# A change to a kernel

A Trainium2 kernel in raw Bass. Each change is traced through the code before it is run; then its result is given, and at the end why.

## The inputs

The reference program's inputs, by name, type and shape:

~~~text
x: float32 [3125, 256]
src: int32 [53125]
dst: int32 [53125]
L0_gnn_w: float32 [1]
L0_gnn_W1: float32 [64, 256]
L0_gnn_W2: float32 [32, 64]
L0_gnn_W3: float32 [256, 32]
L0_mix_Wq: float32 [256, 256]
L0_mix_Wkv: float32 [512, 256]
L0_mix_Wproj: float32 [256, 256]
L0_mix_bproj: float32 [256]
L0_ffn_router_w: float32 [8, 256]
L0_ffn_w1: float32 [8, 256, 256]
L0_ffn_b1: float32 [8, 256]
L0_ffn_w2: float32 [8, 256, 256]
L0_ffn_b2: float32 [8, 256]
~~~

## The kernel

This version passes the check below. Parts that the changes do not touch are left out, as marked.

~~~python
from contextlib import ExitStack
import concourse.bass as bass
import concourse.mybir as mybir
from concourse.alu_op_type import AluOpType as ALU
F32, F16, BF16 = mybir.dt.float32, mybir.dt.float16, mybir.dt.bfloat16
I32, U32 = mybir.dt.int32, mybir.dt.uint32
ACT = mybir.ActivationFunctionType
AX_X = mybir.AxisListType.X
N, D = 3125, 256
NE = 53125
TP = 125
NT = N // TP
J = 5
G = NT // J
EC = NE // TP
P = 128
BT = 18
ST = NT * BT
H1, H2 = 64, 32
NX = 8
HD = 32
EPS = 1e-5
PU = 5
BATCHES = EC // PU
OB = 4
HALF = (EC + 1) // 2
MAGIC = 12582912.0
CA, CB = 3 * TP, 2 * TP
SPAN = [(0, CA), (CA, CA + CB)]
NOWHERE = 600.0
SPILL_BANKS = [(0, 7), (7, 13), (13, 19), (19, 25)]
assert EC % PU == 0 and BATCHES % OB == 1 and NT % 2 == 1 and ST <= 512
def build(nc, a, out):
    ztab = nc.dram_tensor("ztab", (N, 3 * H1), BF16, kind="Internal").ap()
    with ExitStack() as ctx:
        def sb(name, shape, dt=F32):
            return ctx.enter_context(nc.sbuf_tensor(name, shape, dt))
        def sem(name):
            return ctx.enter_context(nc.semaphore(name))
        bank = [ctx.enter_context(nc.psum_tensor(f"bank{i}", [P, 512], F32)) for i in range(8)]
        m0, m1, h0, h1, y0, y1, agg_ps, lg_ps = bank
        yslot = [b[0:TP, 0:D] for b in (y0, y1)]
        hbank = (m0, m1, h0)
        c0, c1 = h1, lg_ps
        by_token = [c0[0:TP, 0:D], c0[0:TP, D:2 * D], c1[0:TP, 0:D], c1[0:TP, D:2 * D], c0[0:TP, 0:D]]
        xb = sb("xb", [TP, NT, D])
        z = sb("z", [TP, NT, H1])
        class Region:
            def __init__(self, name, words):
                self.t, self.at, self.words = sb(name, [P, words]), 0, words
            def restart(self):
                self.at = 0
                return self
            def take(self, rows, n, dt=F32):
                words = n if dt in (F32, I32) else (n + 1) // 2
                v = self.t[0:rows, self.at:self.at + words]
                self.at += words
                assert self.at <= self.words
                return v if dt == F32 else v.bitcast(dt)[:, 0:n]
        r = Region("region_xn", NT * D)
        xnT_all = r.take(P, NT * 2 * TP)
        r.restart()
        tT = r.take(P, 2 * J * TP).rearrange("p (k n) -> p k n", k=2)
        hT = r.take(P, 4 * J * TP).rearrange("p (s f n) -> p s f n", s=2, f=2)
        h1T = r.take(H1, J * TP)
        h2T = r.take(H2, J * TP)
        combT = r.take(NX, J * TP)
        r = Region("region_buckets", NT * EC + 1)
        flat_boh = r.take(TP, NT * EC, F16)
        flat_cnt = r.take(TP, NT * EC, F16)
        boh = flat_boh.rearrange("p (b c) -> p b c", b=NT)
        cnt = flat_cnt.rearrange("p (b c) -> p b c", b=NT)
        r.restart()
        moh = r.take(TP, OB * PU * ST, F16).rearrange("p (b u n) -> p b u n", b=OB, u=PU)
        eqh = r.take(TP, OB * P * PU, F16).rearrange("p (b n u) -> p b n u", b=OB, u=PU)
        soh1 = r.take(TP, OB * P * PU, F16).rearrange("p (b u n) -> p b u n", b=OB, u=PU)
        soh2 = r.take(TP, OB * P * PU, F16).rearrange("p (b n u) -> p b n u", b=OB, u=PU)
        r.restart()
        x2 = r.take(TP, J * D).rearrange("p (j d) -> p j d", j=J)
        tk = r.take(TP, J * D).rearrange("p (j d) -> p j d", j=J)
        acc = r.take(TP, J * D).rearrange("p (j d) -> p j d", j=J)
        mctx = r.take(P, 2 * P).rearrange("p (c n) -> p c n", c=2)
        eq = r.take(P, 4 * TP).rearrange("p (s n) -> p s n", s=2)
        qp = r.take(P, 4 * TP).rearrange("p (s n) -> p s n", s=2)
        den = r.take(P, 4 * TP).rearrange("p (s n) -> p s n", s=2)
        qn = r.take(P, 4 * TP).rearrange("p (s n) -> p s n", s=2)
        hs = r.take(TP, J * H1).rearrange("p (j h) -> p j h", j=J)
        noh = r.take(P, 2 * TP * BT, BF16).rearrange("p (s n c) -> p s n c", s=2, c=BT)
        r = Region("region_rows", J * BT * 3 * H1 // 2)
        prod = r.take(TP, NT * HALF).rearrange("p (b c) -> p b c", b=NT)
        xn = r.take(TP, 2 * D).rearrange("p (s d) -> p s d", s=2)
        kb = r.take(TP, 2 * D).rearrange("p (s d) -> p s d", s=2)
        vb = r.take(TP, 2 * D).rearrange("p (s d) -> p s d", s=2)
        ek = r.take(TP, 2 * D).rearrange("p (s d) -> p s d", s=2)
        r.restart()
        spill_rows = r.take(TP, 3 * H1, BF16).rearrange("p (s h) -> p s h", s=3)
        spill_rhs = r.take(TP, 3 * NT * H1, BF16).rearrange("p (s b h) -> p s b h", s=3, b=NT)
        spill_oh = r.take(TP, TP, BF16)
        spill_in = r.take(TP, NT, BF16)
        spill_dst = r.take(TP, 1, I32)
        r.restart()
        rows = r.take(P, J * BT * 3 * H1, BF16).rearrange("p (r s h) -> p r s h", r=J * BT, s=3)
        r = Region("region_w1", NX * 2 * D)
        zparts = r.take(TP, NT * 3 * H1, BF16).rearrange("p (t s h) -> p t s h", t=NT, s=3)
        zrest = r.take(TP, NT * H1).rearrange("p (t h) -> p t h", t=NT)
        r.restart()
        w1 = r.take(P, NX * 2 * D).rearrange("p (e k f) -> p e k f", e=NX, k=2)
        r = Region("region_w2", NX * 2 * D)
        src = r.take(TP, EC, I32)
        dst = r.take(TP, EC, I32)
        rnd = r.take(TP, EC)
        tile_of = r.take(TP, EC, F16)
        local = r.take(TP, EC)
        val1 = r.take(TP, EC)
# ... lines 115 to 117 left out
        place_row = r.take(TP, EC, F16)
        spilled = r.take(TP, EC)
        place_col = odd
        spill_tile = pos
        r.restart()
        w2 = r.take(P, NX * 2 * D).rearrange("p (e k f) -> p e k f", e=NX, k=2)
        xnT = sb("xnT", [P, 2, 2, TP])
        wq = sb("wq", [P, 2, D])
        wkv = sb("wkv", [P, 2, 2 * D])
        wp = sb("wp", [P, 2, D])
        w1g = sb("w1g", [P, 2, H1])
        w2g = sb("w2g", [H1, H2])
        w3g = sb("w3g", [H2, D])
        rw = sb("rw", [P, 2, NX])
        b1 = sb("b1", [P, NX, 2])
        b2 = sb("b2", [NX, D])
        bp = sb("bp", [1, D])
        wself = sb("wself", [TP, 1])
        ident = sb("ident", [P, P])
        before = sb("before", [TP, TP])
        ones = sb("ones", [TP, TP])
        same_head = sb("same_head", [P, P])
        zeros = sb("zeros", [P, 512], BF16)
# ... lines 141 to 171 left out
        ex = sb("ex", [TP, J, NX])
        exs = sb("exs", [TP, J])
        pw = sb("pw", [TP, J, 2])
        pws = sb("pws", [TP, J])
        pick = sb("pick", [TP, 2, J, NX])
        comb = sb("comb", [TP, J, NX])
        edges_in, gnn_in, mix_in, ffn_in, wx_in = map(sem, ("edges_in", "gnn_in", "mix_in", "ffn_in", "wx_in"))
        x_in = [sem(f"x_in{g}") for g in range(G)]
        pool_set, pool_step, dve_step, act_step = map(sem, ("pool_set", "pool_step", "dve_step", "act_step"))
        stats_done, std_done, shift_done, xn_done = map(sem, ("stats_done", "std_done", "shift_done", "xn_done"))
        t1_ready, t1_copied, z_ready, z_copied = map(sem, ("t1_ready", "t1_copied", "z_ready", "z_copied"))
        zpart0_done, zrest_done, zpart1_done, zparts_done, ztab_stored = map(sem, (
            "zpart0_done", "zrest_done", "zpart1_done", "zparts_done", "ztab_stored"))
        counts_ready, totals_ready, eqh_ready, moh_ready, oh_ready, oh2_ready, oh_used, placed, slots_done = map(sem, (
            "counts_ready", "totals_ready", "eqh_ready", "moh_ready", "oh_ready", "oh2_ready", "oh_used", "placed", "slots_done"))
        spill_known, spill_landed, spill_ready, spill_summed, spill_total, spill_added, values_free = map(sem, (
            "spill_known", "spill_landed", "spill_ready", "spill_summed", "spill_total", "spill_added",
            "values_free"))
        spill_step, stats2_done = map(sem, ("spill_step", "stats2_done"))
        xnT_kept, xn_added, kv_ready, kv_read, ek_done, k_done, ctx_used = map(sem, (
            "xnT_kept", "xn_added", "kv_ready", "kv_read", "ek_done", "k_done", "ctx_used"))
        ctx_ready, ctx_masked, mout_ready, mout_done = map(sem, (
            "ctx_ready", "ctx_masked", "mout_ready", "mout_done"))
        q_ready, eq_done, qp_done, den_ready, den_read, den_inv, qn_done, mix_ready, mix_added = map(sem, (
            "q_ready", "eq_done", "qp_done", "den_ready", "den_read", "den_inv", "qn_done", "mix_ready",
            "mix_added"))
        landed = [sem(f"landed{j}") for j in range(J)]
        noh_ready, bucket_used = map(sem, ("noh_ready", "bucket_used"))
        hs_done, g1_ready, g1_done, g2_ready, g2_done, g3_ready, x2_done = map(sem, (
            "hs_done", "g1_ready", "g1_done", "g2_ready", "g2_done", "g3_ready", "x2_done"))
        var2_done, std2_done, tk_done, t3_ready, tT_done = map(sem, (
            "var2_done", "std2_done", "tk_done", "t3_ready", "tT_done"))
        lg_ready, top_done, ex_done, comb_done, ct_ready, ct_done, b2_ready, acc_set = map(sem, (
            "lg_ready", "top_done", "ex_done", "comb_done", "ct_ready", "ct_done", "b2_ready", "acc_set"))
        h_ready, h_done, y_ready, y_read, stored = map(sem, ("h_ready", "h_done", "y_ready", "y_read", "stored"))
        dst_copied = sem("dst_copied")
        passed = sem("passed")
        def tile(x, t):
            return x[:, bass.ds(t, 1), :].rearrange("p a d -> p (a d)")
        def columns(v, n, w):
            return v[:, bass.ds(n * PU, PU)].rearrange("p (a u) -> p a u", a=1).to_broadcast([TP, w, PU])
        block = ctx.enter_context(nc.Block())
        @block.sync
        def _(sp):
            sp.sem_inc(stored, 16)
            sp.dma_start(src, a["src"].rearrange("(p c) -> p c", p=TP)).then_inc(edges_in, 16)
            sp.dma_start(dst, a["dst"].rearrange("(p c) -> p c", p=TP)).then_inc(edges_in, 16)
            for g in range(G):
                sp.dma_start(xb[:, g * J:(g + 1) * J, :],
                             a["x"].rearrange("(g t p) d -> g p t d", p=TP, g=G)[g]).then_inc(x_in[g], 16)
            sp.dma_start(w1g[:], a["W1T"].rearrange("(k p) h -> p k h", p=P)).then_inc(gnn_in, 16)
            sp.dma_start(wself[:], a["w"].rearrange("(a b) -> a b", a=1).to_broadcast([TP, 1])).then_inc(gnn_in, 16)
            sp.dma_start(w2g[:], a["W2T"]).then_inc(gnn_in, 16)
            sp.dma_start(w3g[:], a["W3T"]).then_inc(gnn_in, 16)
            sp.dma_start(wkv[:], a["WkvT"].rearrange("(k p) h -> p k h", p=P)).then_inc(mix_in, 16)
            sp.dma_start(wq[:], a["WqT"].rearrange("(k p) h -> p k h", p=P)).then_inc(mix_in, 16)
            sp.dma_start(wp[:], a["WpT"].rearrange("(k p) h -> p k h", p=P)).then_inc(mix_in, 16)
            sp.dma_start(bp[:], a["bp"].rearrange("(a d) -> a d", a=1)).then_inc(mix_in, 16)
            sp.dma_start(rw[:], a["rT"].rearrange("(k p) h -> p k h", p=P)).then_inc(ffn_in, 16)
            sp.dma_start(b1[:], a["b1T"].rearrange("p (e k) -> p e k", e=NX)).then_inc(ffn_in, 16)
            sp.dma_start(b2[:], a["b2"]).then_inc(ffn_in, 16)
            sp.wait_ge(zparts_done, 1)
            sp.dma_start(ztab.rearrange("(t p) h -> p t h", p=TP),
                         zparts.rearrange("p t s h -> p t (s h)")).then_inc(ztab_stored, 16)
            sp.wait_ge(ztab_stored, 16)
            sp.dma_start(w1, a["w1"].rearrange("e (k p) f -> p e k f", p=P)).then_inc(wx_in, 16)
            sp.wait_ge(values_free, 1)
            sp.dma_start(w2, a["w2"].rearrange("e (k p) f -> p e k f", p=P)).then_inc(wx_in, 16)
            with sp.Fori(0, G) as i:
                sp.wait_ge(y_read, (i + 1) * NX * J + 2)
                sp.dma_start(out.rearrange("(g j p) d -> g p j d", p=TP, j=J)[bass.ds(i, 1), :, :, :]
                             .rearrange("g p j d -> p (g j) d"), acc).then_inc(stored, 16)
                sp.wait_ge(stored, (i + 2) * 16)
                sp.sem_inc(passed, 1)
        @block.gpsimd
        def _(pool):
            nc.gpsimd.memset(ident[:], 0.0).then_inc(pool_step, 1)
            nc.gpsimd.memset(before[:], 1.0).then_inc(pool_step, 1)
            nc.gpsimd.memset(same_head[:], 1.0).then_inc(pool_step, 1)
# ... lines 251 to 276 left out
            def attention_in(t, s):
                pool.wait_ge(xn_done, t + 1)
                pool.sem_inc(passed, 1)
                nc.gpsimd.tensor_tensor(tile(xb, t), tile(xb, t), xn[:, s, :], ALU.add).then_inc(xn_added, 1)
                pool.wait_ge(t1_copied, t + 3)
                nc.gpsimd.tensor_copy(xnT_all[:, bass.ds(t * (2 * TP), 2 * TP)],
                                      xnT[:, s, :, :].rearrange("p k n -> p (k n)")).then_inc(xnT_kept, 1)
                pool.wait_ge(ek_done, t + 1)
                nc.gpsimd.tensor_tensor(kb[:, s, :], kb[:, s, :], ek[:, s, :], ALU.add).then_inc(k_done, 1)
# ... lines 286 to 289 left out
            def second_value(n, b):
                pool.wait_ge(eqh_ready, n + 1)
                pool.sem_inc(passed, 1)
                nc.gpsimd.tensor_tensor(soh2[:, b, :, :], eqh[:, b, :, :], columns(val2, n, P), ALU.mult
                                        ).then_inc(oh2_ready, 1)
# ... lines 295 to 326 left out
        def _(act):
# ... lines 328 to 331 left out
            def normalize(t, s):
                act.wait_ge(xn_added, t + 1)
                nc.scalar.activation(xn[:, s, :], tile(xb, t), ACT.Identity, scale=rstd[:, bass.ds(t, 1)],
                                     bias=shift[:, bass.ds(t, 1)]).then_inc(xn_done, 1)
            def copy_transposed(t, s):
                act.wait_ge(t1_ready, t + 1)
                act.wait_ge(kv_ready, t + 1)
                act.wait_ge(xnT_kept, t + 1)
                nc.scalar.copy(xnT[:, s, :, :], (m0, m1)[s][:, 0:CB].rearrange("p (k n) -> p k n", k=2)
                               ).then_inc(t1_copied, 1)
            def copy_z(t, s):
                act.wait_ge(z_ready, t + 1)
                nc.scalar.copy(tile(z, t), (h0, h1)[s][0:TP, 0:H1]).then_inc(z_copied, 1)
            def k_and_v(t, s):
                kv = (y0, y1)[s]
# ... lines 347 to 349 left out
                nc.scalar.activation(kb[:, s, :], kv[0:TP, 0:D], ACT.Relu)
                nc.scalar.copy(vb[:, s, :], kv[0:TP, D:2 * D]).then_inc(kv_read, 1)
                act.wait_ge(act_step, t + 1)
                nc.scalar.activation(ek[:, s, :], ek[:, s, :], ACT.Exp, scale=-1.0).then_inc(ek_done, 1)
# ... lines 354 to 359 left out
            def step(t, s):
                copy_transposed(t + 1, 1 - s)
                normalize(t + 2, s)
                copy_z(t, s)
                k_and_v(t, s)
# ... lines 365 to 373 left out
            act.wait_ge(z_copied, NT + 2)
            nc.scalar.copy(zparts[:, :, 0, :], z[:]).then_inc(zpart0_done, 1)
            def first_value(n, b):
                act.wait_ge(eqh_ready, n + 1)
                for u in range(PU):
                    last = nc.scalar.activation(soh1[:, b, u, :], eqh[:, b, :, u], ACT.Copy,
                                                scale=val1[:, bass.ds(n * PU + u, 1)])
                last.then_inc(oh_ready, 1)
            with act.Fori(0, BATCHES // OB // 2) as i:
                for b in range(OB):
                    first_value(i * OB + b, b)
            act.wait_ge(zrest_done, 1)
            nc.scalar.copy(zparts[:, :, 1, :], zrest).then_inc(zpart1_done, 1)
            with act.Fori(BATCHES // OB // 2, BATCHES // OB) as i:
                for b in range(OB):
                    first_value(i * OB + b, b)
            first_value(BATCHES - 1, 0)
            for c in range(2):
                act.wait_ge(mout_ready, c + 1)
                nc.scalar.copy(mout[:, c, :], (m0, m1)[c][:, 0:D]).then_inc(mout_done, 1)
            def q_half(t, s):
                act.wait_ge(q_ready, t + 1)
                act.wait_ge(qp_done, t + 1)
                nc.scalar.activation(eq[:, s, :], (m0, m1)[s][:, 0:CB], ACT.Relu, scale=-1.0).then_inc(act_step, 1)
                act.wait_ge(act_step, t + (NT + 1))
                nc.scalar.activation(eq[:, s, :], eq[:, s, :], ACT.Exp, scale=-1.0).then_inc(eq_done, 1)
            with act.Fori(0, NT // 2) as i:
                for s in range(2):
                    q_half(i * 2 + s, s)
            q_half(NT - 1, 0)
            def relu_g1(g):
                act.wait_ge(g1_ready, g + 1)
                nc.scalar.activation(h1T[:, 0:CA], c0[0:H1, 0:CA], ACT.Relu)
                nc.scalar.activation(h1T[:, CA:CA + CB], c1[0:H1, 0:CB], ACT.Relu).then_inc(g1_done, 1)
            def relu_g2(g):
                act.wait_ge(g2_ready, g + 1)
                nc.scalar.activation(h2T[:, 0:CA], c0[0:H2, 0:CA], ACT.Relu)
                nc.scalar.activation(h2T[:, CA:CA + CB], c1[0:H2, 0:CB], ACT.Relu).then_inc(g2_done, 1)
            def token_scale(g):
                act.wait_ge(var2_done, g + 1)
                nc.scalar.activation(std2[:], mv2[:, :, 1], ACT.Sqrt, bias=epsc[:]).then_inc(std2_done, 1)
            def copy_tokens(g):
                for k, (pa, pb) in enumerate(((c0, c1), (y0, y1))):
                    act.wait_ge(t3_ready, g * 2 + (k + 1))
                    nc.scalar.copy(tT[:, k, 0:CA], pa[:, 0:CA])
                    last = nc.scalar.copy(tT[:, k, CA:CA + CB], pb[:, 0:CB])
                last.then_inc(tT_done, 1)
            relu_g1(0)
            relu_g2(0)
            token_scale(0)
            copy_tokens(0)
            def group(i, following):
                def gelu(e):
                    act.wait_ge(y_ready, i * (NX * J) + max(e, 1) * J)
                    for f in range(2):
                        for v, (lo, hi) in enumerate(SPAN):
                            n = 4 * e + 2 * f + v
                            act.wait_ge(h_ready, i * (4 * NX) + (n + 1))
                            nc.scalar.activation(hT[:, e % 2, f, lo:hi], hbank[n % 3][:, 0:hi - lo], ACT.Gelu,
                                                 bias=b1[:, e, f:f + 1]).then_inc(h_done, 1)
                act.wait_ge(top_done, i + 1)
                nc.scalar.activation(ex[:], ex[:], ACT.Exp).then_inc(ex_done, 1)
                gelu(0)
                gelu(1)
                act.wait_ge(ct_ready, i + 1)
                nc.scalar.copy(combT[:, 0:CA], c0[0:NX, 0:CA])
                nc.scalar.copy(combT[:, CA:CA + CB], c1[0:NX, 0:CB]).then_inc(ct_done, 1)
                for e in range(2, NX):
                    gelu(e)
                    if following is not None and e == 6:
                        relu_g1(following)
                        relu_g2(following)
                if following is not None:
                    token_scale(following)
                    copy_tokens(following)
            with act.Fori(0, G - 1) as i:
# ... lines 450 to 452 left out
        def _(dve):
            step = [0]
            def link(ins):
                step[0] += 1
                ins.then_inc(dve_step, 1)
                dve.wait_ge(dve_step, step[0])
            dve.wait_ge(edges_in, 32)
            link(nc.vector.tensor_scalar(rnd, src, 1.0 / TP, 0.5 / TP - 0.5, ALU.mult, ALU.add))
            link(nc.vector.tensor_scalar(tile_of, rnd, MAGIC, -MAGIC, ALU.add, ALU.add))
# ... lines 462 to 485 left out
            nc.vector.tensor_tensor(edges_of[:, 1:NT], end[:, 1:NT], end[:, 0:NT - 1],
                                    ALU.subtract).then_inc(counts_ready, 1)
            dve.wait_ge(totals_ready, 1)
            above, total = agg_ps[0:TP, 0:NT], agg_ps[0:TP, NT:2 * NT]
# ... lines 490 to 522 left out
            dve.wait_ge(zpart0_done, 1)
            nc.vector.tensor_tensor(zrest, z[:], zparts[:, :, 0, :], ALU.subtract).then_inc(zrest_done, 1)
            with dve.Fori(5, 12) as i:
                for b in range(OB):
                    place(i * OB + b, b)
            dve.wait_ge(gnn_in, 64)
            nc.vector.tensor_scalar(z[:], z[:], wself[:, 0:1], None, ALU.mult)
            dve.wait_ge(zpart1_done, 1)
            nc.vector.tensor_tensor(zparts[:, :, 2, :], zrest, zparts[:, :, 1, :],
                                    ALU.subtract).then_inc(zparts_done, 1)
            with dve.Fori(12, BATCHES // OB) as i:
                for b in range(OB):
                    place(i * OB + b, b)
            place(BATCHES - 1, 0)
            dve.wait_ge(placed, 1)
            got1, got2 = h0[:, 0:ST], h1[:, 0:ST]
            link(nc.vector.tensor_scalar(slot_odd[:], got2, float(P), None, ALU.is_ge))
# ... lines 540 to 542 left out
            with dve.If(dve.value_load(spill[0:1, 0:1], min_val=0, max_val=1) > 0):
# ... lines 544 to 557 left out
                for (b0, b1_), ps in zip(SPILL_BANKS, (m0, m1, y0, y1)):
                    last = nc.vector.tensor_tensor(
                        z[:, b0:b1_, :], z[:, b0:b1_, :],
                        ps[0:TP, 0:(b1_ - b0) * H1].rearrange("p (b h) -> p b h", h=H1), ALU.add)
                last.then_inc(spill_added, 1)
                dve.wait_ge(spill_added, 1)
            dve.sem_inc(values_free, 1)
            dve.wait_ge(ctx_ready, 1)
            for c in range(2):
                nc.vector.tensor_tensor(mctx[:, c, :], lg_ps[:, c * P:(c + 1) * P], same_head[:], ALU.mult)
            link(nc.vector.tensor_copy(ksum[:], lg_ps[:, 2 * P:2 * P + 2]))
            for c in range(2):
                last = nc.vector.tensor_scalar(ksb[:, c, :], same_head[:], ksum[:, c:c + 1], None, ALU.mult)
            last.then_inc(ctx_masked, 1)
            def q_whole(t, s):
                dve.wait_ge(eq_done, t + 1)
                dve.wait_ge(qn_done, t + 1)
                nc.vector.scalar_tensor_tensor(qp[:, s, :], (m0, m1)[s][:, 0:CB], 0.0, eq[:, s, :],
                                               ALU.max, ALU.add).then_inc(qp_done, 1)
            def divide(t, s):
                dve.wait_ge(den_ready, t + 3)
                dve.wait_ge(mix_ready, t + 1)
                nc.vector.tensor_scalar(den[:, s, :], (h0, h1)[s][:, 0:CB], 1e-6, None, ALU.max).then_inc(den_read, 1)
                dve.wait_ge(den_read, t + 3)
                nc.vector.reciprocal(den[:, s, :], den[:, s, :]).then_inc(den_inv, 1)
                dve.wait_ge(den_inv, t + 1)
                nc.vector.tensor_tensor(qn[:, s, :], den[:, s, :], qp[:, s, :], ALU.mult).then_inc(qn_done, 1)
            def mix_add(t, s):
                dve.wait_ge(mix_ready, t + 3)
                nc.vector.tensor_tensor(tile(xb, t), tile(xb, t), yslot[s], ALU.add).then_inc(mix_added, 1)
            def q_step(t, s):
                q_whole(t + 1, 1 - s)
                divide(t, s)
                mix_add(t - 1, 1 - s)
# ... lines 592 to 606 left out
            def node_onehots(g, j):
                dve.wait_ge(bucket_used, g * J + J + max(j - 1, 0))
                dve.sem_inc(passed, 1)
                sources = slot_src[:, bass.ds(g * (J * BT) + j * BT, BT)]
                nc.vector.tensor_tensor(noh[:, j % 2, :, :], iota_node[:],
                                        sources.rearrange("p (a c) -> p a c", a=1).to_broadcast([P, TP, BT]),
                                        ALU.is_equal).then_inc(noh_ready, 1)
# ... lines 614 to 618 left out
            def chain(ins):
                count[0] += 1
                ins.then_inc(dve_step, 1)
                dve.wait_ge(dve_step, count[1] * CHAIN + (link0 + count[0]))
            def add_self(g):
                dve.wait_ge(bucket_used, g * J + 2 * J)
                dve.sem_inc(passed, 1)
                nc.vector.tensor_tensor(hs, z[:, bass.ds(g * J, J), :],
                                        agg_ps[0:TP, 0:J * H1].rearrange("p (j h) -> p j h", j=J),
                                        ALU.add).then_inc(hs_done, 1)
            def add_graph(g, tiles):
                for j in tiles:
                    dve.wait_ge(g3_ready, g * J + (2, 2, 4, 4, 5)[j])
                    nc.vector.scalar_tensor_tensor(x2[:, j, :], by_token[j], 0.0, tile(xb, g * J + j),
                                                   ALU.max, ALU.add).then_inc(x2_done, 1)
                for j in tiles:
                    dve.wait_ge(x2_done, g * J + (j + 1))
                    last = nc.vector.bn_stats(stats2[:, j, :], x2[:, j, :]).then_inc(stats2_done, 1)
            def variance(g):
                dve.wait_ge(stats2_done, g * J + J)
                dve.sem_inc(passed, 1)
                for j in range(J):
                    last = nc.vector.bn_aggr(mv2[:, j, :], stats2[:, j, :])
                last.then_inc(var2_done, 1)
            def normalize_tokens(g):
                dve.wait_ge(std2_done, g + 1)
                chain(nc.vector.reciprocal(rstd2[:], std2[:]))
                chain(nc.vector.scalar_tensor_tensor(shift2[:], mv2[:, :, 0], -1.0, rstd2[:], ALU.mult, ALU.mult))
                for j in range(J):
                    last = nc.vector.tensor_scalar(tk[:, j, :], x2[:, j, :], rstd2[:, j:j + 1], shift2[:, j:j + 1],
                                                   ALU.mult, ALU.add)
                last.then_inc(tk_done, 1)
            add_self(0)
            add_graph(0, range(J))
            variance(0)
            normalize_tokens(0)
            link0, count[0] = link0 + count[0], 0
            dve.sem_inc(y_read, 2)
            def group(i, following):
                count[:] = [0, i]
                dve.wait_ge(y_read, i * (NX * J) + 2)
                dve.wait_ge(lg_ready, i + 1)
                chain(nc.vector.tensor_copy(lg[:].rearrange("p j x -> p (j x)"), c0[0:TP, 0:J * NX]))
                dve.sem_inc(passed, 1)
                for j in range(J):
                    last = nc.vector.max(top[:, j, :], lg[:, j, :])
                chain(last)
                dve.sem_inc(passed, 1)
                for j in range(J):
                    nc.vector.max_index(top_at[:, j, :], top[:, j, :], lg[:, j, :])
                nc.vector.tensor_tensor(ex[:], top[:], top[:, :, 0:1].to_broadcast([TP, J, NX]),
                                        ALU.subtract).then_inc(top_done, 1)
                dve.wait_ge(top_done, i + 1)
                chain(nc.vector.tensor_copy(top_atf[:], top_at[:]))
# ... lines 673 to 693 left out
                dve.wait_ge(stored, i * 16 + 16)
                dve.wait_ge(tk_done, i + 1)
                chain(nc.vector.tensor_tensor(acc, x2, tk, ALU.add))
                for j in range(J):
# ... lines 698 to 700 left out
                def add_expert(e, tiles):
                    for j in tiles:
                        q = e * J + j
                        dve.wait_ge(y_ready, i * (NX * J) + (q + J + 1))
                        if e > 0:
                            dve.wait_ge(y_read, i * (NX * J) + (q - J + 3))
                        nc.vector.scalar_tensor_tensor(acc[:, j, :], yslot[q % 2], comb[:, j, e:e + 1], acc[:, j, :],
                                                       ALU.mult, ALU.add).then_inc(y_read, 1)
                if following is None:
                    for e in range(NX):
# ... lines 711 to 714 left out
                for e in range(NX - 1):
                    add_expert(e, range(J))
                    if e + 2 < J:
                        node_onehots(following, e + 2)
                    if e == 4:
                        add_self(following)
                    if e == 5:
                        add_graph(following, range(4))
                add_graph(following, [4])
                variance(following)
                add_expert(NX - 1, range(2))
                normalize_tokens(following)
                add_expert(NX - 1, range(2, J))
                assert count[0] == CHAIN, count[0]
            with dve.Fori(0, G - 1) as i:
                group(i, i + 1)
            group(G - 1, None)
        @block.tensor
        def _(pe):
            def zero(ps, start):
                w = ps.shape[-1]
                return nc.tensor.matmul(ps, zeros[:, 0:ps.shape[0]], zeros[:, 0:w], start=start, stop=not start,
                                        skip_group_check=True)
            pe.sem_inc(oh_used, OB)
# ... lines 739 to 747 left out
            def transpose(t, s):
                pe.wait_ge(xn_done, t + 1)
                pe.wait_ge(t1_copied, t + 1)
                for k in range(2):
                    last = nc.tensor.transpose((m0, m1)[s][:, k * TP:(k + 1) * TP],
                                               xn[:, s, k * P:(k + 1) * P], ident[0:TP, 0:TP])
                last.then_inc(t1_ready, 1)
# ... lines 755 to 775 left out
            def step(t, s):
                transpose(t + 1, 1 - s)
                z_k_v(t, s)
                context(t - 1, 1 - s)
            transpose(0, 0)
            transpose(1, 1)
            pe.wait_ge(gnn_in, 64)
            pe.wait_ge(mix_in, 64)
            z_k_v(0, 0)
            with pe.Fori(0, 2) as i:
# ... lines 786 to 817 left out
            zero(got[0], False)
            zero(got[1], False).then_inc(placed, 1)
            pe.wait_ge(kv_read, NT + 2)
            pe.wait_ge(spill_known, 1)
# ... lines 822 to 843 left out
            def queries(t, s):
                pe.wait_ge(qp_done, t + 1)
                for c in range(2):
                    for k in range(2):
                        last = nc.tensor.matmul((m0, m1)[s][:, c * TP:(c + 1) * TP], wq[:, k, c * P:(c + 1) * P],
                                                xnT_all[:, bass.ds(t * (2 * TP) + k * TP, TP)],
                                                start=(k == 0), stop=(k == 1))
                last.then_inc(q_ready, 1)
            def denominators(t, s):
                pe.wait_ge(qp_done, t + 3)
                pe.wait_ge(den_read, t + 1)
                for c in range(2):
                    last = nc.tensor.matmul((h0, h1)[s][:, c * TP:(c + 1) * TP], ksb[:, c, :],
                                            qp[:, s, c * TP:(c + 1) * TP], start=True, stop=True)
                last.then_inc(den_ready, 1)
            def attend(t, s):
                pe.wait_ge(qn_done, t + 3)
                pe.wait_ge(mix_added, t + 1)
                nc.tensor.matmul(yslot[s], ones[0:1, 0:TP], bp[:], start=True, stop=False)
                for c in range(2):
                    last = nc.tensor.matmul(yslot[s], qn[:, s, c * TP:(c + 1) * TP], mout[:, c, :],
                                            start=False, stop=(c == 1))
                last.then_inc(mix_ready, 1)
            def q_step(t, s):
                queries(t + 2, s)
                denominators(t + 1, 1 - s)
                attend(t, s)
# ... lines 871 to 891 left out
            def graph1(g):
                pe.wait_ge(hs_done, g + 1)
                pe.sem_inc(passed, 1)
                for j in range(J):
                    ps = c0[0:H1, j * TP:(j + 1) * TP] if j < 3 else c1[0:H1, (j - 3) * TP:(j - 2) * TP]
                    last = nc.tensor.transpose(ps, hs[:, j, :], ident[0:TP, 0:TP])
                last.then_inc(g1_ready, 1)
            def graph2(g):
                pe.wait_ge(g1_done, g + 1)
                pe.sem_inc(passed, 1)
                for (lo, hi), ps in zip(SPAN, (c0, c1)):
                    last = nc.tensor.matmul(ps[0:H2, 0:hi - lo], w2g[:], h1T[:, lo:hi], start=True, stop=True)
                last.then_inc(g2_ready, 1)
            def graph3(g, tiles):
                pe.wait_ge(g2_done, g + 1)
                for j in tiles:
                    if j == 4:
                        pe.wait_ge(x2_done, g * J + 2)
                    nc.tensor.matmul(by_token[j], h2T[:, j * TP:(j + 1) * TP], w3g[:],
                                     start=True, stop=True).then_inc(g3_ready, 1)
            def transpose_tokens(g):
                pe.wait_ge(tk_done, g + 1)
                for k, (pa, pb) in enumerate(((c0, c1), (y0, y1))):
                    if k == 1:
                        pe.wait_ge(y_read, g * (NX * J) + 2)
                    for j in range(J):
                        ps = pa[:, j * TP:(j + 1) * TP] if j < 3 else pb[:, (j - 3) * TP:(j - 2) * TP]
                        last = nc.tensor.transpose(ps, tk[:, j, k * P:(k + 1) * P], ident[0:TP, 0:TP])
                    last.then_inc(t3_ready, 1)
            pe.wait_ge(mix_added, NT + 2)
            graph1(0)
            graph2(0)
            graph3(0, range(J))
            transpose_tokens(0)
            pe.wait_ge(wx_in, 32)
            pe.wait_ge(ffn_in, 48)
            pe.sem_inc(h_done, 3)
            pe.sem_inc(y_ready, J)
            def group(i, following):
                pe.wait_ge(tT_done, i + 1)
                for j in range(J):
                    for k in range(2):
                        last = nc.tensor.matmul(c0[0:TP, j * NX:(j + 1) * NX], tT[:, k, j * TP:(j + 1) * TP],
                                                rw[:, k, :], start=(k == 0), stop=(k == 1))
                last.then_inc(lg_ready, 1)
                def first_layer(e):
                    for f in range(2):
                        for v, (lo, hi) in enumerate(SPAN):
                            n = 4 * e + 2 * f + v
                            pe.wait_ge(h_done, i * (4 * NX) + max(n + 1, 3))
                            for k in range(2):
                                last = nc.tensor.matmul(hbank[n % 3][:, 0:hi - lo], w1[:, e, k, f * P:(f + 1) * P],
                                                        tT[:, k, lo:hi], start=(k == 0), stop=(k == 1))
                            last.then_inc(h_ready, 1)
                def second_layer(e):
                    pe.wait_ge(h_done, i * (4 * NX) + (4 * e + 7))
                    for j in range(J):
                        q = e * J + j
                        pe.wait_ge(y_read, i * (NX * J) + (q + 1))
                        for f in range(2):
                            last = nc.tensor.matmul(yslot[q % 2], hT[:, e % 2, f, j * TP:(j + 1) * TP],
                                                    w2[:, e, f, :], start=(f == 0), stop=(f == 1))
                        last.then_inc(y_ready, 1)
                first_layer(0)
                first_layer(1)
                pe.wait_ge(comb_done, i + 1)
                for j in range(J):
                    ps = c0[0:NX, j * TP:(j + 1) * TP] if j < 3 else c1[0:NX, (j - 3) * TP:(j - 2) * TP]
                    last = nc.tensor.transpose(ps, comb[:, j, :], ident[0:TP, 0:TP])
                last.then_inc(ct_ready, 1)
                pe.wait_ge(ct_done, i + 1)
                for j in range(J):
                    if j == 4:
                        pe.wait_ge(acc_set, i * J + 2)
                    nc.tensor.matmul(by_token[j], combT[:, j * TP:(j + 1) * TP], b2[:],
                                     start=True, stop=True).then_inc(b2_ready, 1)
                for e in range(NX):
                    if 1 <= e < NX - 1:
                        first_layer(e + 1)
                    if following is None:
                        second_layer(e)
                        continue
                    if e < J:
                        sum_bucket(following, e)
                    if e == 5:
                        graph1(following)
                    if e == 6:
                        graph3(following, range(4))
                    second_layer(e)
                    if e == 5:
                        graph2(following)
                    if e == 6:
                        graph3(following, [4])
                if following is not None:
                    transpose_tokens(following)
# ... lines 987 to 989 left out
CHAIN = 15
def kernel(**inputs):
# ... lines 992 to 1005 left out
    a = {k: nc.dram_tensor(f"in_{k}", v.shape, mybir.dt.from_np(v.dtype), kind="ExternalInput").ap()
         for k, v in arrays.items()}
    out = nc.dram_tensor("out", (N, D), F32, kind="ExternalOutput").ap()
# ... lines 1009 to 1012 left out
~~~

## The check

Each version is built for the chip and then run in the instruction-level simulator with its race detector on. The run must end, and the outputs must be finite and agree with the reference within bounds. A version can fail by a data race, a semaphore race, a deadlock, NaN or inf, wrong values, a read of memory that it has not written, or a refusal by the build. The simulator fills memory that was never written with NaN and refuses most reads of bytes that still belong to an earlier tile.

## Change 1, to the kernel above

~~~diff
--- before.py
+++ after.py
@@ -3,6 +3,7 @@
 import concourse.mybir as mybir
 from concourse.alu_op_type import AluOpType as ALU
 F32, F16, BF16 = mybir.dt.float32, mybir.dt.float16, mybir.dt.bfloat16
+F32R = mybir.dt.float32r
 I32, U32 = mybir.dt.int32, mybir.dt.uint32
 ACT = mybir.ActivationFunctionType
 AX_X = mybir.AxisListType.X
@@ -27,6 +28,9 @@
 MAGIC = 12582912.0
 CA, CB = 3 * TP, 2 * TP
 SPAN = [(0, CA), (CA, CA + CB)]
+WR = J * TP + 1
+SPAN_R = [(0, 314), (314, WR)]
+NEW = 4
 NOWHERE = 600.0
 SPILL_BANKS = [(0, 7), (7, 13), (13, 19), (19, 25)]
 assert EC % PU == 0 and BATCHES % OB == 1 and NT % 2 == 1 and ST <= 512
@@ -47,10 +51,16 @@
         z = sb("z", [TP, NT, H1])
         class Region:
             def __init__(self, name, words):
-                self.t, self.at, self.words = sb(name, [P, words]), 0, words
+                with nc.sbuf_tensor(name, [P, words], F32) as first:
+                    self.t, self.at, self.words = first, 0, words
+                self.rounded = sb(name + "_r", [P, words], F32R)
             def restart(self):
                 self.at = 0
                 return self
+            def take_rounded(self, rows, n):
+                self.at += n
+                assert self.at <= self.words
+                return self.rounded[0:rows, self.at - n:self.at]
             def take(self, rows, n, dt=F32):
                 words = n if dt in (F32, I32) else (n + 1) // 2
                 v = self.t[0:rows, self.at:self.at + words]
@@ -60,11 +70,13 @@
         r = Region("region_xn", NT * D)
         xnT_all = r.take(P, NT * 2 * TP)
         r.restart()
-        tT = r.take(P, 2 * J * TP).rearrange("p (k n) -> p k n", k=2)
+        t_hi = r.take_rounded(P, 2 * WR).rearrange("p (k n) -> p k n", k=2)
+        t_lo = r.take_rounded(P, 2 * WR).rearrange("p (k n) -> p k n", k=2)
         hT = r.take(P, 4 * J * TP).rearrange("p (s f n) -> p s f n", s=2, f=2)
         h1T = r.take(H1, J * TP)
         h2T = r.take(H2, J * TP)
-        combT = r.take(NX, J * TP)
+        combT = h1T[0:NX, :]
+        lgT = h2T[0:NX, :]
         r = Region("region_buckets", NT * EC + 1)
         flat_boh = r.take(TP, NT * EC, F16)
         flat_cnt = r.take(TP, NT * EC, F16)
@@ -79,12 +91,14 @@
         x2 = r.take(TP, J * D).rearrange("p (j d) -> p j d", j=J)
         tk = r.take(TP, J * D).rearrange("p (j d) -> p j d", j=J)
         acc = r.take(TP, J * D).rearrange("p (j d) -> p j d", j=J)
-        mctx = r.take(P, 2 * P).rearrange("p (c n) -> p c n", c=2)
         eq = r.take(P, 4 * TP).rearrange("p (s n) -> p s n", s=2)
         qp = r.take(P, 4 * TP).rearrange("p (s n) -> p s n", s=2)
-        den = r.take(P, 4 * TP).rearrange("p (s n) -> p s n", s=2)
+        den = r.take(P, 4 * TP)
+        mctx = den[:, 0:2 * P].rearrange("p (c n) -> p c n", c=2)
+        den = den.rearrange("p (s n) -> p s n", s=2)
         qn = r.take(P, 4 * TP).rearrange("p (s n) -> p s n", s=2)
         hs = r.take(TP, J * H1).rearrange("p (j h) -> p j h", j=J)
+        w1_hi_b = r.take_rounded(P, (NX - NEW) * 2 * D).rearrange("p (e k f) -> p e k f", e=NX - NEW, k=2)
         noh = r.take(P, 2 * TP * BT, BF16).rearrange("p (s n c) -> p s n c", s=2, c=BT)
         r = Region("region_rows", J * BT * 3 * H1 // 2)
         prod = r.take(TP, NT * HALF).rearrange("p (b c) -> p b c", b=NT)
@@ -105,6 +119,8 @@
         zrest = r.take(TP, NT * H1).rearrange("p (t h) -> p t h", t=NT)
         r.restart()
         w1 = r.take(P, NX * 2 * D).rearrange("p (e k f) -> p e k f", e=NX, k=2)
+        r.restart()
+        w1_lo = r.take_rounded(P, NX * 2 * D).rearrange("p (e k f) -> p e k f", e=NX, k=2)
         r = Region("region_w2", NX * 2 * D)
         src = r.take(TP, EC, I32)
         dst = r.take(TP, EC, I32)
@@ -121,6 +137,9 @@
         spill_tile = pos
         r.restart()
         w2 = r.take(P, NX * 2 * D).rearrange("p (e k f) -> p e k f", e=NX, k=2)
+        w1_hi_a = sb("w1_hi_a", [P, NEW, 2, D], F32R)
+        rw_hi = sb("rw_hi", [P, 2, NX], F32R)
+        rw_lo = sb("rw_lo", [P, 2, NX], F32R)
         xnT = sb("xnT", [P, 2, 2, TP])
         wq = sb("wq", [P, 2, D])
         wkv = sb("wkv", [P, 2, 2 * D])
@@ -175,7 +194,7 @@
         pws = sb("pws", [TP, J])
         pick = sb("pick", [TP, 2, J, NX])
         comb = sb("comb", [TP, J, NX])
-        edges_in, gnn_in, mix_in, ffn_in, wx_in = map(sem, ("edges_in", "gnn_in", "mix_in", "ffn_in", "wx_in"))
+        edges_in, gnn_in, mix_in, ffn_in, w2_in = map(sem, ("edges_in", "gnn_in", "mix_in", "ffn_in", "w2_in"))
         x_in = [sem(f"x_in{g}") for g in range(G)]
         pool_set, pool_step, dve_step, act_step = map(sem, ("pool_set", "pool_step", "dve_step", "act_step"))
         stats_done, std_done, shift_done, xn_done = map(sem, ("stats_done", "std_done", "shift_done", "xn_done"))
@@ -188,6 +207,8 @@
             "spill_known", "spill_landed", "spill_ready", "spill_summed", "spill_total", "spill_added",
             "values_free"))
         spill_step, stats2_done = map(sem, ("spill_step", "stats2_done"))
+        w1_in, w1_hi_done, w1_lo_done, t_hi_done, t_lo_done, lgT_ready, lgT_done, pad_set = map(sem, (
+            "w1_in", "w1_hi_done", "w1_lo_done", "t_hi_done", "t_lo_done", "lgT_ready", "lgT_done", "pad_set"))
         xnT_kept, xn_added, kv_ready, kv_read, ek_done, k_done, ctx_used = map(sem, (
             "xnT_kept", "xn_added", "kv_ready", "kv_read", "ek_done", "k_done", "ctx_used"))
         ctx_ready, ctx_masked, mout_ready, mout_done = map(sem, (
@@ -199,8 +220,8 @@
         noh_ready, bucket_used = map(sem, ("noh_ready", "bucket_used"))
         hs_done, g1_ready, g1_done, g2_ready, g2_done, g3_ready, x2_done = map(sem, (
             "hs_done", "g1_ready", "g1_done", "g2_ready", "g2_done", "g3_ready", "x2_done"))
-        var2_done, std2_done, tk_done, t3_ready, tT_done = map(sem, (
-            "var2_done", "std2_done", "tk_done", "t3_ready", "tT_done"))
+        var2_done, std2_done, tk_done, t3_ready = map(sem, (
+            "var2_done", "std2_done", "tk_done", "t3_ready"))
         lg_ready, top_done, ex_done, comb_done, ct_ready, ct_done, b2_ready, acc_set = map(sem, (
             "lg_ready", "top_done", "ex_done", "comb_done", "ct_ready", "ct_done", "b2_ready", "acc_set"))
         h_ready, h_done, y_ready, y_read, stored = map(sem, ("h_ready", "h_done", "y_ready", "y_read", "stored"))
@@ -210,6 +231,8 @@
             return x[:, bass.ds(t, 1), :].rearrange("p a d -> p (a d)")
         def columns(v, n, w):
             return v[:, bass.ds(n * PU, PU)].rearrange("p (a u) -> p a u", a=1).to_broadcast([TP, w, PU])
+        def w1_hi(e):
+            return w1_hi_a[:, e, :, :] if e < NEW else w1_hi_b[:, e - NEW, :, :]
         block = ctx.enter_context(nc.Block())
         @block.sync
         def _(sp):
@@ -234,9 +257,9 @@
             sp.dma_start(ztab.rearrange("(t p) h -> p t h", p=TP),
                          zparts.rearrange("p t s h -> p t (s h)")).then_inc(ztab_stored, 16)
             sp.wait_ge(ztab_stored, 16)
-            sp.dma_start(w1, a["w1"].rearrange("e (k p) f -> p e k f", p=P)).then_inc(wx_in, 16)
+            sp.dma_start(w1, a["w1"].rearrange("e (k p) f -> p e k f", p=P)).then_inc(w1_in, 16)
             sp.wait_ge(values_free, 1)
-            sp.dma_start(w2, a["w2"].rearrange("e (k p) f -> p e k f", p=P)).then_inc(wx_in, 16)
+            sp.dma_start(w2, a["w2"].rearrange("e (k p) f -> p e k f", p=P)).then_inc(w2_in, 16)
             with sp.Fori(0, G) as i:
                 sp.wait_ge(y_read, (i + 1) * NX * J + 2)
                 sp.dma_start(out.rearrange("(g j p) d -> g p j d", p=TP, j=J)[bass.ds(i, 1), :, :, :]
@@ -388,6 +411,12 @@
                 for b in range(OB):
                     first_value(i * OB + b, b)
             first_value(BATCHES - 1, 0)
+            act.wait_ge(w1_in, 16)
+            act.wait_ge(ffn_in, 48)
+            act.wait_ge(placed, 1)
+            nc.scalar.copy(rw_hi[:], rw[:]).then_inc(w1_hi_done, 1)
+            for e in range(NX):
+                nc.scalar.copy(w1_hi(e), w1[:, e, :, :]).then_inc(w1_hi_done, 1)
             for c in range(2):
                 act.wait_ge(mout_ready, c + 1)
                 nc.scalar.copy(mout[:, c, :], (m0, m1)[c][:, 0:D]).then_inc(mout_done, 1)
@@ -415,25 +444,30 @@
             def copy_tokens(g):
                 for k, (pa, pb) in enumerate(((c0, c1), (y0, y1))):
                     act.wait_ge(t3_ready, g * 2 + (k + 1))
-                    nc.scalar.copy(tT[:, k, 0:CA], pa[:, 0:CA])
-                    last = nc.scalar.copy(tT[:, k, CA:CA + CB], pb[:, 0:CB])
-                last.then_inc(tT_done, 1)
+                    for (lo, hi), ps in zip(SPAN, (pa, pb)):
+                        nc.scalar.copy(t_hi[:, k, lo:hi], ps[:, 0:hi - lo]).then_inc(t_hi_done, 1)
             relu_g1(0)
             relu_g2(0)
             token_scale(0)
             copy_tokens(0)
             def group(i, following):
-                def gelu(e):
+                def gelu(e, halves=range(2)):
                     act.wait_ge(y_ready, i * (NX * J) + max(e, 1) * J)
-                    for f in range(2):
-                        for v, (lo, hi) in enumerate(SPAN):
-                            n = 4 * e + 2 * f + v
+                    for f in halves:
+                        for v, (lo, hi) in enumerate(SPAN_R):
+                            n, hi = 4 * e + 2 * f + v, min(hi, J * TP)
                             act.wait_ge(h_ready, i * (4 * NX) + (n + 1))
                             nc.scalar.activation(hT[:, e % 2, f, lo:hi], hbank[n % 3][:, 0:hi - lo], ACT.Gelu,
                                                  bias=b1[:, e, f:f + 1]).then_inc(h_done, 1)
+                act.wait_ge(lgT_ready, i + 1)
+                for (lo, hi), ps in zip(SPAN_R, (c0, c1)):
+                    hi = min(hi, J * TP)
+                    last = nc.scalar.copy(lgT[:, lo:hi], ps[0:NX, 0:hi - lo])
+                last.then_inc(lgT_done, 1)
+                gelu(0, [0])
                 act.wait_ge(top_done, i + 1)
                 nc.scalar.activation(ex[:], ex[:], ACT.Exp).then_inc(ex_done, 1)
-                gelu(0)
+                gelu(0, [1])
                 gelu(1)
                 act.wait_ge(ct_ready, i + 1)
                 nc.scalar.copy(combT[:, 0:CA], c0[0:NX, 0:CA])
@@ -569,6 +603,13 @@
             for c in range(2):
                 last = nc.vector.tensor_scalar(ksb[:, c, :], same_head[:], ksum[:, c:c + 1], None, ALU.mult)
             last.then_inc(ctx_masked, 1)
+            dve.wait_ge(w1_hi_done, NX + 1)
+            dve.wait_ge(w1_in, 16)
+            dve.wait_ge(ffn_in, 48)
+            nc.vector.tensor_tensor(rw_lo[:], rw[:], rw_hi[:].bitcast(F32), ALU.subtract)
+            for e in range(NX):
+                last = nc.vector.tensor_tensor(w1_lo[:, e, :, :], w1[:, e, :, :], w1_hi(e).bitcast(F32), ALU.subtract)
+            last.then_inc(w1_lo_done, 1)
             def q_whole(t, s):
                 dve.wait_ge(eq_done, t + 1)
                 dve.wait_ge(qn_done, t + 1)
@@ -648,12 +689,23 @@
                     last = nc.vector.tensor_scalar(tk[:, j, :], x2[:, j, :], rstd2[:, j:j + 1], shift2[:, j:j + 1],
                                                    ALU.mult, ALU.add)
                 last.then_inc(tk_done, 1)
+            def low_tokens(g):
+                for k, (pa, pb) in enumerate(((c0, c1), (y0, y1))):
+                    for v, ((lo, hi), ps) in enumerate(zip(SPAN, (pa, pb))):
+                        dve.wait_ge(t_hi_done, g * 4 + (k * 2 + v + 1))
+                        last = nc.vector.tensor_tensor(t_lo[:, k, lo:hi], ps[:, 0:hi - lo],
+                                                       t_hi[:, k, lo:hi].bitcast(F32), ALU.subtract)
+                last.then_inc(t_lo_done, 1)
+            dve.sem_inc(y_read, 2)
             add_self(0)
+            nc.vector.tensor_copy(t_hi[:, :, WR - 1:WR], zeros[:, 0:2].rearrange("p (k a) -> p k a", a=1))
+            nc.vector.tensor_copy(t_lo[:, :, WR - 1:WR], zeros[:, 0:2].rearrange("p (k a) -> p k a", a=1)
+                                  ).then_inc(pad_set, 1)
             add_graph(0, range(J))
             variance(0)
             normalize_tokens(0)
+            low_tokens(0)
             link0, count[0] = link0 + count[0], 0
-            dve.sem_inc(y_read, 2)
             def group(i, following):
                 count[:] = [0, i]
                 dve.wait_ge(y_read, i * (NX * J) + 2)
@@ -725,6 +777,7 @@
                 add_expert(NX - 1, range(2))
                 normalize_tokens(following)
                 add_expert(NX - 1, range(2, J))
+                low_tokens(following)
                 assert count[0] == CHAIN, count[0]
             with dve.Fori(0, G - 1) as i:
                 group(i, i + 1)
@@ -923,26 +976,30 @@
             graph2(0)
             graph3(0, range(J))
             transpose_tokens(0)
-            pe.wait_ge(wx_in, 32)
+            pe.wait_ge(w2_in, 16)
             pe.wait_ge(ffn_in, 48)
+            pe.wait_ge(w1_lo_done, 1)
+            pe.wait_ge(pad_set, 1)
             pe.sem_inc(h_done, 3)
             pe.sem_inc(y_ready, J)
             def group(i, following):
-                pe.wait_ge(tT_done, i + 1)
-                for j in range(J):
-                    for k in range(2):
-                        last = nc.tensor.matmul(c0[0:TP, j * NX:(j + 1) * NX], tT[:, k, j * TP:(j + 1) * TP],
-                                                rw[:, k, :], start=(k == 0), stop=(k == 1))
-                last.then_inc(lg_ready, 1)
-                def first_layer(e):
-                    for f in range(2):
-                        for v, (lo, hi) in enumerate(SPAN):
+                def product(ps, hi_lo, lo, hi):
+                    steps = [(k, w, t) for k in range(2) for w, t in ((0, t_hi), (0, t_lo), (1, t_hi))]
+                    for n, (k, w, t) in enumerate(steps):
+                        last = nc.tensor.matmul(ps, hi_lo[w][:, k, :], t[:, k, lo:hi],
+                                                start=(n == 0), stop=(n == len(steps) - 1))
+                    return last
+                pe.wait_ge(t_lo_done, i + 1)
+                for (lo, hi), ps in zip(SPAN_R, (c0, c1)):
+                    last = product(ps[0:NX, 0:hi - lo], (rw_hi[:], rw_lo[:]), lo, hi)
+                last.then_inc(lgT_ready, 1)
+                def first_layer(e, halves=range(2)):
+                    for f in halves:
+                        parts = [w[:, :, f * P:(f + 1) * P] for w in (w1_hi(e), w1_lo[:, e, :, :])]
+                        for v, (lo, hi) in enumerate(SPAN_R):
                             n = 4 * e + 2 * f + v
                             pe.wait_ge(h_done, i * (4 * NX) + max(n + 1, 3))
-                            for k in range(2):
-                                last = nc.tensor.matmul(hbank[n % 3][:, 0:hi - lo], w1[:, e, k, f * P:(f + 1) * P],
-                                                        tT[:, k, lo:hi], start=(k == 0), stop=(k == 1))
-                            last.then_inc(h_ready, 1)
+                            product(hbank[n % 3][:, 0:hi - lo], parts, lo, hi).then_inc(h_ready, 1)
                 def second_layer(e):
                     pe.wait_ge(h_done, i * (4 * NX) + (4 * e + 7))
                     for j in range(J):
@@ -952,7 +1009,14 @@
                             last = nc.tensor.matmul(yslot[q % 2], hT[:, e % 2, f, j * TP:(j + 1) * TP],
                                                     w2[:, e, f, :], start=(f == 0), stop=(f == 1))
                         last.then_inc(y_ready, 1)
-                first_layer(0)
+                first_layer(0, [0])
+                pe.wait_ge(lgT_done, i + 1)
+                pe.sem_inc(passed, 1)
+                for j in range(J):
+                    last = nc.tensor.transpose(c0[0:TP, j * NX:(j + 1) * NX], lgT[:, j * TP:(j + 1) * TP],
+                                               ident[0:NX, 0:NX])
+                last.then_inc(lg_ready, 1)
+                first_layer(0, [1])
                 first_layer(1)
                 pe.wait_ge(comb_done, i + 1)
                 for j in range(J):
~~~

### Trace

1. Hunks in order.
- F32R, WR = 626, SPAN_R = (0,314),(314,626) and NEW = 4 are added.
- Region allocates `name`, frees it, and allocates `name_r` in F32R; `take_rounded` carves from that.
- region_xn: tT becomes t_hi and t_lo; combT aliases h1T; lgT aliases h2T.
- region_buckets: mctx moves into den, w1_hi_b is added, and noh shifts.
- w1_lo overlays w1; w1_hi_a, rw_hi and rw_lo are new. Semaphores: wx_in splits into w1_in and w2_in, tT_done goes, eight names are added.
- ACT: rounding copies, t_hi copies, the lgT copy, and gelu split in halves.
- DVE: weight residuals, low_tokens, pad writes, and the y_read preset moved earlier.
- PE: three-term products, transposed logits, and first_layer(0) split.

2. Do the regions still fit? region_xn: 1252 + 1252 + 2500 + 625 + 625 = 6254, against 6400. region_buckets: 3840 for x2, tk and acc; four of 500 give 5840; hs 6160; w1_hi_b adds 4*512 and gives 8208; noh adds 2250 and gives 10458, against 10626. region_w1 holds 4096 either way. The assertions hold. Outside the regions, growth is 8192 + 128 bytes per partition. Visible tensors come to roughly 190 KB, but lines 141-171 are left out, so the total cannot be formed.

3. Do `first` and `rounded` share bytes? The context manager frees `first` on exit, and the next allocation has the same size, 128 rows by `words` four-byte elements. With a stack allocator they coincide. The printed code contains no tensor entered between them. That reuse of a freed handle rests on the allocator; the Trainium skill does not say.

4. Who owns w1_hi_b's words 6160..8208 before ACT writes them? soh1 is 5780..7060 and soh2 is 7060..8340. ACT has `act.wait_ge(placed, 1)`, and PE's increment comes on the last zero() after every placing matmul. The Trainium skill says matmuls complete in program order, so the soh reads have ended. mctx at 4840..5096 sits on eqh (4500..5780), and DVE writes it after its own `placed` wait. The eqh readers produced the soh values that PE consumed. Closed.

5. Could divide(0) overwrite mctx in den before PE reads it for mout? The mout lines are left out. `den_ready, t + 3` needs a real denominators matmul, if the preset is two like the other pairs. That matmul needs qp, hence q_half on ACT, which runs after ACT's mout copies following `mout_ready`. This orders the mctx reads before any den write.

6. w1 split. ACT waits `w1_in, 16` and `ffn_in, 48` (three DMAs), then increments w1_hi_done 1 + 8 = 9 times. DVE waits `NX + 1` = 9, then writes w1_lo[e] over w1[e] elementwise, address for address. All ACT reads of w1 are finished by then. PE waits `w1_lo_done, 1`, on the last DVE subtraction, after rw_lo in the same strict FIFO. Could this cycle? w1_in needs ztab_stored, which needs zparts_done, which DVE gives before its last place loop. values_free precedes the new DVE waits. No cycle.

7. Pad column. DVE writes column 625 of t_hi and t_lo for both k from `zeros`, after add_self(0). Their bytes were xnT_all; DVE has already waited for mix_ready of every tile, so the queries matmuls that read xnT_all are done. PE waits `pad_set, 1`. ACT and DVE later write only 0..625 through SPAN, so the pad lasts. `zeros` was used by zero() before `placed`, so it is written.

8. First transition. `dve.sem_inc(y_read, 2)` now precedes add_self(0). transpose_tokens(0) needs `y_read >= 2` for k = 1, and low_tokens(0) waits for t_hi_done 3 and 4, which depend on it; the old position would block. Does the early preset free y0/y1 too soon? PE has `pe.wait_ge(mix_added, NT + 2)` earlier, so the yslot reads are complete.

9. Banks in copy_tokens and low_tokens. ACT reads c0, c1, y0, y1 with one increment each; DVE waits g*4 + 1, 2, 3, 4 before the same bank. For g = 0, DVE reads c0 after count 1 while ACT reads c1. For g = 4 the waits are 17..20, and totals are 16 + 4. No bank is shared at one moment. PE overwrites c0/c1 only after `t_lo_done, i + 1`; y0/y1 also come later in its stream. The removed tT_done wait is covered, because t_lo follows every t_hi copy.

10. Is t_hi or t_lo overwritten while experts read it? The next t3_ready comes from transposes issued after all first_layer matmuls, so both reads are done by in-order completion.

11. Logits. The products write c0[0:8,0:314] and c1[0:8,0:312], six matmuls each with start on the first only. ACT copies 314 and 311 columns into lgT, covering 0..625. PE waits `lgT_done, i + 1`, then transposes [8,125] with ident 8x8 into c0[0:125, j*8:...]. DVE reads after lg_ready. ACT's c0 read precedes its lgT_done copy in FIFO, so no engine collides on c0.

12. Aliases lgT/h2T and combT/h1T. lgT's write follows lgT_ready, after graph3 read h2T in PE order. relu_g2(following) waits g2_ready, later than the lgT transposes. combT is written after ct_ready, past graph2; relu_g1(following) waits g1_ready at e = 5, after the b2 matmuls. Each overwrite has a semaphore.

13. Split deadlock? i = 0: PE first_layer(0,[0]) needs h_done 3, which is preset. It then waits for lgT_done, which ACT gives before gelu. n = 2 needs 3; n = 3 needs 4, from gelu n = 0, placed before ACT's top_done wait. DVE gets lg_ready between. Middle i = 2: the base is 64 and the waits are 67, 67, 67, 68. Last i = 4: base 128 and the same shape. Second layer needs 4e + 7, all four parts of e. No cycle.

14. Operands. Product operands are F32R at both sides, written as F32R by ACT or DVE; moving widths 314 and 312 are even and under 512. DVE subtractions take one PSUM input at most. The hi/lo split drops only lo*lo, far below ordinary fp32r error. low_tokens adds no chain() call, so CHAIN = 15 stands.

15. noh now reaches 10458, over the old cnt tail. cnt's lower words already went to soh1 and soh2 before `placed`, so its whole-array use is over; noh is DVE-written after that wait.

16. No fault has been established. The riskiest new access is DVE's in-place w1_lo over w1, closed by `dve.wait_ge(w1_hi_done, NX + 1)`. Remaining doubts are the unseen SBUF total and the freed-handle alias. The forecast is a pass.

Verdict before the run: it passes the check (chance of passing: 75 in 100).

### Result

The version passed the check.

## Why change 1 passed

A near version deadlocked:

~~~text
DeadlockException: Deadlock detected!
simulate(): machine quiescent with 19 timeline(s) still parked — deadlock:
  Core 0: DVE waits for ACT, ACT waits for PE, PE waits for DVE.
  The program has branches, so an instruction said to be still to come may never run.
  Core 0: DVE is stuck at I-2500 (TensorTensor, kernel.py:696): t_hi_done (Sem148) is 2 and must be >= 3. ACT I-1185 (TensorCopy, kern
~~~

From that version to this one:

~~~diff
--- before.py
+++ after.py
@@ -195,5 +195,5 @@
         pick = sb("pick", [TP, 2, J, NX])
         comb = sb("comb", [TP, J, NX])
-        edges_in, gnn_in, mix_in, ffn_in, wx_in = map(sem, ("edges_in", "gnn_in", "mix_in", "ffn_in", "wx_in"))
+        edges_in, gnn_in, mix_in, ffn_in, w2_in = map(sem, ("edges_in", "gnn_in", "mix_in", "ffn_in", "w2_in"))
         x_in = [sem(f"x_in{g}") for g in range(G)]
         pool_set, pool_step, dve_step, act_step = map(sem, ("pool_set", "pool_step", "dve_step", "act_step"))
@@ -260,5 +260,5 @@
             sp.dma_start(w1, a["w1"].rearrange("e (k p) f -> p e k f", p=P)).then_inc(w1_in, 16)
             sp.wait_ge(values_free, 1)
-            sp.dma_start(w2, a["w2"].rearrange("e (k p) f -> p e k f", p=P)).then_inc(wx_in, 16)
+            sp.dma_start(w2, a["w2"].rearrange("e (k p) f -> p e k f", p=P)).then_inc(w2_in, 16)
             with sp.Fori(0, G) as i:
                 sp.wait_ge(y_read, (i + 1) * NX * J + 2)
@@ -697,4 +697,5 @@
                                                        t_hi[:, k, lo:hi].bitcast(F32), ALU.subtract)
                 last.then_inc(t_lo_done, 1)
+            dve.sem_inc(y_read, 2)
             add_self(0)
             nc.vector.tensor_copy(t_hi[:, :, WR - 1:WR], zeros[:, 0:2].rearrange("p (k a) -> p k a", a=1))
@@ -706,5 +707,4 @@
             low_tokens(0)
             link0, count[0] = link0 + count[0], 0
-            dve.sem_inc(y_read, 2)
             def group(i, following):
                 count[:] = [0, i]
@@ -977,5 +977,5 @@
             graph3(0, range(J))
             transpose_tokens(0)
-            pe.wait_ge(wx_in, 32)
+            pe.wait_ge(w2_in, 16)
             pe.wait_ge(ffn_in, 48)
             pe.wait_ge(w1_lo_done, 1)
@@ -1012,4 +1012,5 @@
                 first_layer(0, [0])
                 pe.wait_ge(lgT_done, i + 1)
+                pe.sem_inc(passed, 1)
                 for j in range(J):
                     last = nc.tensor.transpose(c0[0:TP, j * NX:(j + 1) * NX], lgT[:, j * TP:(j + 1) * TP],
~~~

The fragile place is the first hand-over through y0 and y1. `transpose_tokens(0)` issues its k = 0 transposes once `tk_done` is given, but for k = 1 PE stops at `pe.wait_ge(y_read, g * (NX * J) + 2)`, that is 2. ACT needs `t3_ready` 2 before it copies y0 and y1 into `t_hi`, and the new `low_tokens(0)` makes DVE wait for those copies.

In the near version `dve.sem_inc(y_read, 2)` stood after `low_tokens(0)`. k = 0 yields two `t_hi_done` increments, from c0 and c1. DVE then waits for 3, ACT for `t3_ready` 2, and PE for the `y_read` that DVE would give only later. The message shows this: `t_hi_done` is 2 and must be >= 3, and DVE waits for ACT, ACT for PE, PE for DVE.

The diff also removes a second fault, which that run did not reach. In the near version only the w2 load increments `wx_in`, by 16, while PE has `pe.wait_ge(wx_in, 32)` after `transpose_tokens(0)`. Moving the preset alone would have left PE blocked there; `w2_in` with a wait for 16 mends it. The added `pe.sem_inc(passed, 1)` has no part in the reported cycle.

In the kernel before the change DVE had no such wait before its `sem_inc`, so the late position was harmless.

This version gives the preset before `add_self(0)`. The early release frees no unread bank, because PE has already passed `pe.wait_ge(mix_added, NT + 2)`. Later groups get the value from `add_expert`, whose last call precedes `low_tokens(following)`. The rule comes from the code: an increment placed behind a wait on the same engine cannot feed the chain that meets that wait.

On a chip. No chip run of this version is shown, and a pass in the simulator leaves that open.

The trace in hindsight. The forecast was right. Step 8 decided it: it says `low_tokens(0)` needs `t_hi_done` 3 and 4, which depend on the preset, and "the old position would block"; the near run shows exactly that. Recounted: regions 6254 and 10458 words, `w1_hi_done` 9, `t_hi_done` 17 to 20 for g = 4, `h_done` 67, 67, 67, 68 for i = 2. Steps 3 and 2 left the freed-handle alias and the SBUF total open; the passing build and run settle both for this version. Step 5 assumed a preset of two and left-out mout lines, and step 15 assumed the end of `cnt` use from left-out lines. The last step names the `w1_lo` overwrite as riskiest, although step 8 had found the tighter place.

To carry over. When a change adds a wait to an engine's prologue, check every preset increment which that engine issues afterwards: follow the wait's chain through the other engines and see whether it needs one of those presets.
